# A change to a kernel

A Trainium2 kernel in Tile for eight cores. Each change is traced through the code before it is run; then its result is given, and at the end why.

## The inputs

From the reference program:

~~~python
kernel_name = 'mk_xattn_ffn_d2_seqx_r4_dc2b4e'
~~~

The reference program's inputs, by name, type and shape, before any split over the cores:

~~~text
x: bfloat16 [8, 256, 256]
ctx_1024: bfloat16 [8, 256, 256]
L0_xattn_Wq: bfloat16 [256, 256]
L0_xattn_bq: bfloat16 [256]
L0_xattn_Wk: bfloat16 [256, 256]
L0_xattn_bk: bfloat16 [256]
L0_xattn_Wv: bfloat16 [256, 256]
L0_xattn_bv: bfloat16 [256]
L0_xattn_Wo: bfloat16 [256, 256]
L0_xattn_bo: bfloat16 [256]
L0_ffn_router_weight: bfloat16 [8, 256]
L0_ffn_w1: bfloat16 [8, 512, 256]
L0_ffn_w2: bfloat16 [8, 256, 256]
L1_xattn_Wq: bfloat16 [256, 256]
L1_xattn_bq: bfloat16 [256]
L1_xattn_Wk: bfloat16 [256, 256]
L1_xattn_bk: bfloat16 [256]
L1_xattn_Wv: bfloat16 [256, 256]
L1_xattn_bv: bfloat16 [256]
L1_ffn_router_w: bfloat16 [8, 256]
L1_ffn_actor_w1: bfloat16 [50, 256]
L1_ffn_actor_b1: bfloat16 [50]
L1_ffn_actor_w2: bfloat16 [6, 50]
L1_ffn_actor_b2: bfloat16 [6]
L1_ffn_gate_w: bfloat16 [8, 672, 256]
L1_ffn_up_w: bfloat16 [8, 672, 256]
L1_ffn_down_w: bfloat16 [8, 256, 672]
~~~

## The kernel

This version passes the check below.

~~~python
import concourse.bass as bass
from concourse import mybir
from concourse.masks import make_identity
BF = mybir.dt.bfloat16
H16 = mybir.dt.float16
F = mybir.dt.float32
A = mybir.ActivationFunctionType
AX = mybir.AxisListType
OP = mybir.AluOpType
EPS = 1e-5
RG = [list(range(8))]
def input_shard_spec():
    b = ("core_a", "core_b", "hbm")
    return {"x": (b, None, None), "ctx_1024": (b, None, None)}
def kernel(tc, ins, outs):
    nc = tc.nc
    from contextlib import ExitStack
    with ExitStack() as es:
        cst = es.enter_context(tc.sbuf_pool(name="cst", bufs=1))
        class Stream:
            pass
        S = []
        for t in range(2):
            st = Stream()
            st.t = t
            st.wk = es.enter_context(tc.sbuf_pool(name=f"wk{t}", bufs=1))
            st.wk4 = es.enter_context(tc.sbuf_pool(name=f"wq{t}", bufs=8))
            st.lg = es.enter_context(tc.psum_pool(name=f"plg{t}", bufs=1))
            S.append(st)
        U = [es.enter_context(tc.psum_pool(name=f"pun{i}", bufs=1)) for i in range(4)]
        tr = es.enter_context(tc.psum_pool(name="ptr", bufs=1))
        pfl = es.enter_context(tc.psum_pool(name="pfl", bufs=1))
        es.enter_context(tc.manual_schedule())
        busy = [None, None]
        used = [0, 0, 0, 0, 0]
        def bank(pool, name, dt=F, own2=False):
            if isinstance(pool, int):
                own = [0, 1] if pool == 0 else [2, 3]
                if busy[1 - pool] is None and not own2:
                    own = [0, 1, 2, 3]
                i = min(own, key=lambda j: used[j])
                used[4] += 1
                used[i] = used[4]
                pool = U[i]
            return pool.tile([128, 512 if dt == F else 1024], dt, tag="b", name=name)
        def full(name):
            ap = ins[name]
            return ap[tuple(slice(None) for _ in ap.shape)]
        def fl2(ap):
            return ap.rearrange("p a b -> p (a b)")
        W = {}
        P0, P1 = "L0_xattn_", "L1_xattn_"
        def mkw(key, eng):
            W[key] = cst.tile([128, 3, 256], BF, name=key)
            eng.memset(W[key][:, 2, :], 0.0)
        def loadw(key, bias, eng, eng2):
            t = W[key]
            eng.dma_start(out=t[:, 0:2, :], in_=full(key).rearrange("(k p) n -> p k n", p=128))
            eng2.dma_start(out=t[0:1, 2, :], in_=full(bias).unsqueeze(0))
        ident1 = cst.tile([128, 1], H16, name="ident1")
        nc.gpsimd.memset(ident1[:], 1.0)
        zer = cst.tile([128, 128], H16, name="zer")
        nc.vector.memset(zer[:], 1.0)
        flb = [None]
        def fill(n, cols=128):
            if flb[0] is None:
                flb[0] = bank(pfl, "flb")
            for _ in range(n):
                nc.tensor.matmul(flb[0][:, 0:cols], zer[:], zer[:, 0:cols], start=True, stop=True, skip_group_check=True)
        ident = cst.tile([128, 128], H16, name="ident")
        make_identity(nc, ident[:])
        xb = cst.tile([128, 2, 256], BF, name="xb")
        ctxT = cst.tile([128, 2, 256], BF, name="ctxT")
        nc.sync.dma_start_transpose(out=ctxT[:], in_=full("ctx_1024").rearrange("o s h -> (o s) h"))
        nc.scalar.dma_start(out=xb[:], in_=full("x").rearrange("o (t p) h -> p (o t) h", p=128))
        VA = {}
        for l in range(2):
            VA[l] = cst.tile([128, 2, 16, 17], H16, name=f"VA{l}")
            nc.gpsimd.memset(VA[l][:, :, :, 16:17], 1.0)
        for k in ("Wk", "Wq", "Wv", "Wo"):
            mkw(P0 + k, nc.gpsimd)
        loadw(P0 + "Wk", P0 + "bk", nc.scalar, nc.gpsimd)
        loadw(P0 + "Wq", P0 + "bq", nc.scalar, nc.gpsimd)
        loadw(P0 + "Wv", P0 + "bv", nc.sync, nc.gpsimd)
        loadw(P0 + "Wo", P0 + "bo", nc.sync, nc.gpsimd)
        ones = cst.tile([128, 256], BF, name="ones")
        mhalf = cst.tile([128, 1], F, name="mhalf")
        nc.vector.memset(mhalf[:], -0.5)
        QW, KW, KT = {}, {}, {}
        for l in range(2):
            KW[l] = cst.tile([128, 3, 16, 32], BF, name=f"WkP{l}")
            QW[l] = cst.tile([128, 3, 16, 32], BF, name=f"WqP{l}")
        nc.vector.memset(KW[0][:], 0.0)
        nc.vector.memset(QW[0][:], 0.0)
        nc.vector.memset(ones[:], 1.0)
        w1T, w2T, gT, uT, dT = [], [], [], [], []
        w1f = full("L0_ffn_w1").rearrange("e i h -> (e i) h")
        w2f = full("L0_ffn_w2").rearrange("e h i -> (e h) i")
        gf = full("L1_ffn_gate_w").rearrange("e i h -> (e i) h")
        uf = full("L1_ffn_up_w").rearrange("e i h -> (e i) h")
        df = full("L1_ffn_down_w").rearrange("e h i -> (e h) i")
        def ldT(lst, name, shape, src):
            t = cst.tile(shape, BF, name=f"{name}{len(lst)}")
            nc.sync.dma_start_transpose(out=t[:], in_=src)
            lst.append(t)
        for c in range(4):
            ldT(w1T, "w1T", [128, 2, 1024], w1f[c * 1024:(c + 1) * 1024, :])
            if c % 2 == 0:
                ldT(w2T, "w2T", [128, 2, 1024], w2f[c * 512:c * 512 + 1024, :])
        for c in range(4):
            ldT(gT, "gT", [128, 2, 1344], gf[c * 1344:(c + 1) * 1344, :])
            ldT(uT, "uT", [128, 2, 1344], uf[c * 1344:(c + 1) * 1344, :])
            ldT(dT, "dT", [128, 5, 512], df[c * 512:(c + 1) * 512, 0:640])
        def prep_pads(l, eng, nm):
            dst = (KW if nm == "k" else QW)[l]
            eng.tensor_copy(dst[:, :, :, 0:16], W[f"L{l}_xattn_W{nm}"][:].rearrange("p k (h d) -> p k h d", d=16))
            eng.memset(dst[0:1, 2, :, 16:17], 4.0 if nm == "k" else (-3.0, -4.0)[l])
        def kv_k(l, pool, gp, dve=False):
            if gp == 0:
                KT[l] = cst.tile([128, 4, 256], H16, name=f"KT{l}")
            pt = bank(pool, "kps")
            for gi in range(2):
                g = gp * 2 + gi
                for k in range(3):
                    nc.tensor.matmul(pt[:, gi * 256:(gi + 1) * 256], fl2(KW[l][:, k, 4 * g:4 * g + 4, :]), ctxT[:, k, :] if k < 2 else ones[:], start=(k == 0), stop=(k == 2))
                    if gi * 3 + k < 5:
                        yield
            o = fl2(KT[l][:, 2 * gp:2 * gp + 2, :])
            if dve:
                nc.vector.tensor_scalar(out=o, in0=pt[:], scalar1=0.25, scalar2=None, op0=OP.mult)
            else:
                nc.scalar.activation(o, pt[:], A.Copy, scale=0.25)
            yield
        def kv_v(l, pool):
            va = VA[l]
            pt = bank(pool, "vps")
            for kb in range(2):
                for k in range(3):
                    nc.tensor.matmul(pt[:, kb * 256:(kb + 1) * 256], ctxT[:, k, kb * 128:(kb + 1) * 128] if k < 2 else ones[:, 0:128], W[f"L{l}_xattn_Wv"][:, k, :], start=(k == 0), stop=(k == 2))
                    if kb * 3 + k < 5:
                        yield
            nc.vector.tensor_copy(va[:, :, :, 0:16], pt[:].rearrange("p (k h d) -> p k h d", k=2, d=16))
            yield
        def kv1():
            flb[0] = None
            yield from kv_k(1, pfl, 0, True)
            yield from kv_k(1, pfl, 1, True)
            yield from kv_v(1, pfl)
            yield
            prep_router()
            yield
            while True:
                fill(2)
                yield
        tab = ["exp"]
        tiny = cst.tile([128, 1], F, name="tiny")
        def table(name):
            if tab[0] != name:
                nc.scalar.activation(tiny[:], mhalf[:], A.Exp if name == "exp" else A.Silu)
                tab[0] = name
        def evac(o, i, dve):
            if dve:
                nc.vector.tensor_copy(o, i)
            else:
                nc.scalar.activation(o, i, A.Copy)
        rcs = cst.tile([128, 2, 2, 16], F, name="rcs")
        flag = cst.tile([1, 1], mybir.dt.int32, name="flag")
        def safe():
            ok = cst.tile([128, 2, 2, 16], F, name="ok")
            okl = cst.tile([128, 2, 2, 16], F, name="okl")
            for l, lo, hi in ((0, 0.005, 6e4), (1, 0.005, 6e4)):
                nc.vector.tensor_scalar(out=okl[:, l], in0=rcs[:, l], scalar1=1 / hi, scalar2=None, op0=OP.is_gt)
                nc.vector.scalar_tensor_tensor(out=ok[:, l], in0=rcs[:, l], scalar=1 / lo, in1=okl[:, l], op0=OP.is_lt, op1=OP.mult)
            yield
            om = cst.tile([128, 1], F, name="om")
            nc.vector.tensor_reduce(out=om[:], in_=ok[:].rearrange("p a b c -> p (a b c)"), axis=AX.X, op=OP.min)
            omh = cst.tile([128, 1], H16, name="omh")
            nc.vector.tensor_copy(omh[:], om[:])
            yield
            fp = bank(tr, "flagps")
            nc.tensor.matmul(fp[0:1, 0:1], omh[:], ident1[:], start=True, stop=True)
            yield
            nc.vector.tensor_scalar(out=flag[:], in0=fp[0:1, 0:1], scalar1=-1.0, scalar2=128.0, op0=OP.mult, op1=OP.add)
            yield
        def g_max(l, s):
            q1 = s.q1
            nm = s.wk.tile([128, 16, 32], H16, name="nm")
            nc.vector.memset(nm[:], 0.0)
            for gp in range(2):
                for j in range(4):
                    r = slice(32 * j, 32 * j + 32)
                    sb = bank(s.t, "smax")
                    for gi in range(2):
                        nc.tensor.matmul(sb[:, gi * 256:(gi + 1) * 256], q1[r, 2 * gp + gi, :], KT[l][r, 2 * gp + gi, :], start=True, stop=True)
                    h0 = 8 * gp + j
                    nc.vector.tensor_reduce(out=nm[:, h0:h0 + 5:4, 16], in_=sb[:].rearrange("p (g s) -> p g s", g=2), axis=AX.X, op=OP.max, negate=True)
                    yield 0.6
            pt = bank(tr, "nmT", H16)
            for g in range(4):
                nc.tensor.transpose(pt[:, g * 128:(g + 1) * 128], fl2(nm[:, 4 * g:4 * g + 4, :]), ident[:])
            s.q1 = s.wk.tile([128, 4, 128], H16, name="q2")
            nc.vector.tensor_tensor(out=fl2(s.q1[:]), in0=fl2(q1[:]), in1=pt[:, 0:512], op=OP.add)
            yield 0.6
        def g_ln(s, src, tag, dve=False, tb=None):
            wk = s.wk
            st = wk.tile([128, 6], F, name="st")
            mv = wk.tile([128, 2], F, name="mv")
            nc.vector.bn_stats(st[:], src)
            yield 0.45
            nc.vector.bn_aggr(mv[:], st[:])
            rstd = wk.tile([128, 1], F, name="rstd")
            nc.vector.tensor_scalar(out=mv[:, 1:2], in0=mv[:, 1:2], scalar1=EPS, scalar2=None, op0=OP.add)
            nc.gpsimd.tensor_tensor(out=rstd[:], in0=mv[:, 1:2], in1=mhalf[:], op=OP.pow)
            yield 0.95
            xn = wk.tile([128, 256], H16, name="xn")
            nc.vector.tensor_scalar(out=xn[:], in0=src, scalar1=mv[:, 0:1], scalar2=rstd[:], op0=OP.subtract, op1=OP.mult)
            yield 0.4
            pt = bank(tb or tr, "xTps", H16)
            for k in range(2):
                nc.tensor.transpose(pt[:, k * 128:(k + 1) * 128], xn[:, k * 128:(k + 1) * 128], ident[:])
            s.hT = wk.tile([128, 2, 128], H16, name="hT" + tag)
            evac(fl2(s.hT[:]), pt[:, 0:256], dve)
            yield 0.7
        def g_q(l, s, dve=False):
            qps = bank(tr, "qps")
            for g in range(4):
                for k in range(3):
                    nc.tensor.matmul(qps[:, g * 128:(g + 1) * 128], fl2(QW[l][:, k, 4 * g:4 * g + 4, :]), s.hT[:, k, :] if k < 2 else ones[:, 0:128], start=(k == 0), stop=(k == 2))
            s.q1 = s.wk.tile([128, 4, 128], H16, name="q1")
            evac(fl2(s.q1[:]), qps[:], dve)
            yield 1.4
        def g_attn(l, s, ahead, side=None, npc=3):
            ops = s.ops = bank(s.lg, "ops")
            q1, sbs, Es = s.q1, {}, {}
            def scores(b):
                gp, j = b // 4, b % 4
                r = slice(32 * j, 32 * j + 32)
                sb = sbs[b] = bank(s.t, "st", own2=(l == 1))
                for kb in range(2):
                    for gi in range(2):
                        g, c = 2 * gp + gi, (kb * 2 + gi) * 128
                        nc.tensor.matmul(sb[:, c:c + 128], KT[l][r, g, kb * 128:(kb + 1) * 128], q1[r, g, :], start=True, stop=True)
            for b in range(ahead):
                scores(b)
            yield 0.4
            for b in range(8):
                gp, j = b // 4, b % 4
                E = s.wk4.tile([128, 2, 2, 128], H16, name="E")
                nc.scalar.activation(E[:].rearrange("p a b c -> p (a b c)"), sbs[b][:], A.Exp)
                if b + ahead < 8:
                    scores(b + ahead)
                elif busy[1 - s.t] is None and side is None:
                    fill(4)
                if side is not None:
                    for _ in range(npc):
                        next(side, None)
                elif busy[1 - s.t] is None:
                    fill(4)
                for gi in range(2):
                    h = 8 * gp + 4 * gi + j
                    for kb in range(2):
                        nc.tensor.matmul(ops[:, h * 17:h * 17 + 17], E[:, kb, gi, :], VA[l][:, kb, h, :], start=(b == 0 and gi == 0 and kb == 0), stop=(kb == 1), skip_group_check=True)
                yield 0.5
        def g_norm(l, s, src, dve=False):
            wk = s.wk
            ov = s.ops[:, 0:272].rearrange("p (h d) -> p h d", d=17)
            rc = rcs[:, l, s.t, :]
            nc.vector.reciprocal(rc, ov[:, :, 16])
            yield 0.3
            rcb = rc.unsqueeze(2).to_broadcast([128, 16, 16])
            xo = wk.tile([128, 256], F, name=f"xo{l}")
            cx = wk.tile([128, 256], H16 if l == 0 else F, name=f"cx{l}")
            nc.vector.tensor_tensor(out=cx[:].rearrange("p (h d) -> p h d", d=16), in0=ov[:, :, 0:16], in1=rcb, op=OP.mult)
            if l == 0:
                yield 0.5
                pt = bank(tr, "cTps", H16)
                for k in range(2):
                    nc.tensor.transpose(pt[:, k * 128:(k + 1) * 128], cx[:, k * 128:(k + 1) * 128], ident[:])
                cT = wk.tile([128, 2, 128], H16, name="cT")
                evac(fl2(cT[:]), pt[:, 0:256], dve)
                yield 0.8
                po = bank(tr, "wops")
                for k in range(3):
                    nc.tensor.matmul(po[:, 0:256], cT[:, k, :] if k < 2 else ones[:, 0:128], W["L0_xattn_Wo"][:, k, :], start=(k == 0), stop=(k == 2))
                nc.vector.tensor_tensor(out=xo[:], in0=po[:, 0:256], in1=src, op=OP.add)
                yield 0.8
            else:
                nc.vector.tensor_tensor(out=xo[:], in0=cx[:], in1=src, op=OP.add)
                yield 0.8
            s.x = xo[:]
        rT, aT, dL = [], {}, []
        tri = cst.tile([128, 8, 8], F, name="tri")
        rwn = cst.tile([8, 2, 256], BF, name="rwn")
        aw1n = cst.tile([50, 256], BF, name="aw1n")
        aw2n = cst.tile([6, 50], BF, name="aw2n")
        dn = cst.tile([128, 2, 8, 32], BF, name="dn")
        identb = cst.tile([128, 128], BF, name="identb")
        b1z = cst.tile([128, 56], BF, name="b1z")
        def loads2():
            g = nc.gpsimd
            g.dma_start(out=rwn[:, 0, :], in_=full("L0_ffn_router_weight"))
            g.dma_start(out=rwn[:, 1, :], in_=full("L1_ffn_router_w"))
            g.dma_start(out=aw1n[:], in_=full("L1_ffn_actor_w1"))
            g.dma_start(out=aw2n[:], in_=full("L1_ffn_actor_w2"))
            for k in "kvq":
                mkw(P1 + "W" + k, g)
                loadw(P1 + "W" + k, P1 + "b" + k, g, g)
            g.memset(tri[:], 0.0)
            for e in range(1, 8):
                g.memset(tri[:, e, 0:e], 1.0)
            g.memset(KW[1][:], 0.0)
            prep_pads(1, g, "k")
            g.memset(QW[1][:], 0.0)
            g.memset(b1z[:], 0.0)
        def loads3():
            g = nc.gpsimd
            prep_pads(1, g, "q")
            for b in range(2):
                g.dma_start(out=dn[:, b], in_=df[:, 640:672].rearrange("(e b p) i -> b p e i", b=2, p=128)[b])
            g.dma_start(out=b1z[0:1, 0:50], in_=full("L1_ffn_actor_b1").unsqueeze(0))
            g.dma_start(out=b1z[0:1, 50:56], in_=full("L1_ffn_actor_b2").unsqueeze(0))
        def prep_router():
            pt = bank(tr, "rwps", BF)
            for l in range(2):
                for k in range(2):
                    nc.tensor.transpose(pt[:, (2 * l + k) * 8:(2 * l + k) * 8 + 8], rwn[:, l, k * 128:(k + 1) * 128], identb[0:8, 0:8])
            for k in range(2):
                nc.tensor.transpose(pt[:, 64 + 64 * k:64 + 64 * k + 50], aw1n[:, k * 128:(k + 1) * 128], identb[0:50, 0:50])
            nc.tensor.transpose(pt[0:50, 256:262], aw2n[:], identb[0:6, 0:6])
            r = cst.tile([128, 4, 8], BF, name="rT")
            nc.vector.tensor_copy(fl2(r[:]), pt[:, 0:32])
            rT.append(r)
            a1 = cst.tile([128, 2, 50], BF, name="a1T")
            nc.vector.tensor_copy(a1[:], pt[:, 64:192].rearrange("p (k a) -> p k a", k=2)[:, :, 0:50])
            a2 = cst.tile([50, 6], BF, name="a2T")
            nc.vector.tensor_scalar(out=a2[:], in0=pt[0:50, 256:262], scalar1=0.5, scalar2=None, op0=OP.mult)
            aT["1"], aT["2"] = a1, a2
        def prep_dl():
            pt = bank(tr, "dlps", BF)
            for gq in range(2):
                for b in range(2):
                    nc.tensor.transpose(pt[:, (gq * 2 + b) * 128:(gq * 2 + b) * 128 + 128], fl2(dn[:, b, 4 * gq:4 * gq + 4, :]), identb[:])
            d = cst.tile([128, 2, 256], BF, name="dL")
            nc.vector.tensor_copy(fl2(d[:]), pt[:, 0:512])
            dL.append(d)
        def g_router(l, s):
            wk, hT = s.wk, s.hT
            lp = bank(tr, "lps")
            for k in range(2):
                nc.tensor.matmul(lp[:, 0:8], hT[:, k, :], rT[0][:, 2 * l + k, :], start=(k == 0), stop=(k == 1))
            lg = wk.tile([128, 8], F, name="lg")
            nc.vector.tensor_copy(lg[:], lp[:, 0:8])
            yield
            if l == 1:
                ap = bank(tr, "aps")
                for k in range(2):
                    nc.tensor.matmul(ap[0:50, 0:128], aT["1"][:, k, :], hT[:, k, :], start=(k == 0), stop=False)
                nc.tensor.matmul(ap[0:50, 0:128], b1z[:, 0:50], ones[:, 0:128], start=False, stop=True)
            m8 = wk.tile([128, 1], F, name="m8")
            nc.vector.tensor_reduce(out=m8[:], in_=lg[:], axis=AX.X, op=OP.max)
            gt = wk.tile([128, 8, 8], F, name="gt")
            eq = wk.tile([128, 8, 8], F, name="eq")
            lj = lg[:].unsqueeze(1).to_broadcast([128, 8, 8])
            le = lg[:].unsqueeze(2).to_broadcast([128, 8, 8])
            nc.vector.tensor_tensor(out=eq[:], in0=lj, in1=le, op=OP.is_equal)
            nc.vector.tensor_tensor(out=gt[:], in0=lj, in1=le, op=OP.is_gt)
            nc.gpsimd.tensor_tensor(out=eq[:], in0=eq[:], in1=tri[:], op=OP.mult)
            nc.gpsimd.tensor_tensor(out=gt[:], in0=gt[:], in1=eq[:], op=OP.add)
            ld = wk.tile([128, 8], F, name="ld")
            nc.vector.tensor_scalar(out=ld[:], in0=lg[:], scalar1=m8[:], scalar2=None, op0=OP.subtract)
            yield
            th = wk.tile([128, 8], F, name="th")
            nc.scalar.activation(th[:], ld[:], A.Tanh, scale=0.5)
            if l == 1:
                ax = wk.tile([50, 128], F, name="ax")
                nc.vector.tensor_copy(ax[:], ap[0:50, 0:128])
                a2 = wk.tile([50, 128], F, name="a2")
                nc.gpsimd.tensor_tensor(out=a2[:], in0=ax[:], in1=ax[:], op=OP.mult)
                nc.gpsimd.tensor_scalar(out=a2[:], in0=a2[:], scalar1=0.044715, scalar2=1.0, op0=OP.mult, op1=OP.add)
                nc.gpsimd.tensor_tensor(out=a2[:], in0=a2[:], in1=ax[:], op=OP.mult)
            yield
            dd = wk.tile([128, 8], F, name="dd")
            rk = wk.tile([128, 8], F, name="rk")
            nc.vector.tensor_scalar(out=dd[:], in0=th[:], scalar1=-1.0, scalar2=1.0, op0=OP.mult, op1=OP.add)
            nc.vector.tensor_reduce(out=rk[:], in_=gt[:], axis=AX.X, op=OP.add)
            nc.vector.reciprocal(dd[:], dd[:])
            yield
            ex = wk.tile([128, 8], F, name="ex")
            nc.vector.scalar_tensor_tensor(out=ex[:], in0=th[:], scalar=1.0, in1=dd[:], op0=OP.add, op1=OP.mult)
            cb = wk.tile([128, 8], F, name="cb")
            sm = wk.tile([128, 1], F, name="sm")
            rsm = wk.tile([128, 1], F, name="rsm")
            sc = wk.tile([128, 8], F, name="sc")
            if l == 0:
                yield
                nc.vector.scalar_tensor_tensor(out=cb[:], in0=rk[:], scalar=1.5, in1=ex[:], op0=OP.is_lt, op1=OP.mult)
                yield
                nc.vector.tensor_reduce(out=sm[:], in_=cb[:], axis=AX.X, op=OP.add)
                nc.vector.reciprocal(rsm[:], sm[:])
                nc.vector.tensor_scalar(out=sc[:], in0=cb[:], scalar1=rsm[:], scalar2=None, op0=OP.mult)
                s.sc = sc
                return
            nc.scalar.activation(a2[:], a2[:], A.Tanh, scale=0.7978845608028654)
            yield
            nc.vector.tensor_reduce(out=sm[:], in_=ex[:], axis=AX.X, op=OP.add)
            ag = wk.tile([50, 128], H16, name="ag")
            nc.vector.scalar_tensor_tensor(out=ag[:], in0=a2[:], scalar=1.0, in1=ax[:], op0=OP.add, op1=OP.mult)
            al = wk.tile([128, 8], F, name="al")
            nc.gpsimd.memset(al[:], -1e30)
            nc.vector.reciprocal(rsm[:], sm[:])
            yield
            ap = bank(tr, "alps")
            nc.tensor.matmul(ap[:, 0:6], ag[:], aT["2"][:], start=True, stop=False)
            nc.tensor.matmul(ap[:, 0:6], ones[:, 0:128], b1z[:, 50:56], start=False, stop=True)
            yield
            nc.vector.tensor_scalar(out=al[:, 0:6], in0=ap[:, 0:6], scalar1=-30.0, scalar2=30.0, op0=OP.max, op1=OP.min)
            yield
            mx = wk.tile([128, 8], F, name="mx")
            mi = wk.tile([128, 8], mybir.dt.uint32, name="mi")
            nc.vector.max(mx[:], al[:])
            nc.vector.max_index(mi[:], mx[:], al[:])
            yield
            kf = wk.tile([128, 1], F, name="kf")
            nc.vector.tensor_copy(kf[:], mi[:, 0:1])
            nc.vector.scalar_tensor_tensor(out=cb[:], in0=rk[:], scalar=kf[:], in1=ex[:], op0=OP.is_le, op1=OP.mult)
            nc.vector.tensor_scalar(out=sc[:], in0=cb[:], scalar1=rsm[:], scalar2=None, op0=OP.mult)
            s.sc = sc
            yield
            scr = wk.tile([128, 8, 32], H16, name="scr")
            nc.gpsimd.tensor_copy(scr[:], sc[:].unsqueeze(2).to_broadcast([128, 8, 32]))
            yield
            yield
            bp = bank(tr, "bp")
            for gq in range(2):
                nc.tensor.matmul(bp[:, gq * 128:gq * 128 + 128], fl2(scr[:, 4 * gq:4 * gq + 4, :]), ident[:], start=True, stop=True)
            yield
            s.sbc = wk.tile([128, 256], H16, name="sbc")
            nc.scalar.activation(s.sbc[:], bp[:, 0:256], A.Copy)
        yfree = []
        def ybank(s, l):
            if l == 0:
                s.yb = pfl if s.yb is s.lg else s.lg
                if s.yb is pfl:
                    flb[0] = None
                return bank(s.yb, "y")
            if not yfree:
                yfree.extend([S[0].lg, pfl])
            if s.yb is not None:
                yfree.append(s.yb)
            s.yb = yfree.pop(0)
            if s.yb is pfl:
                flb[0] = None
            return bank(s.yb, "y")
        def mgu(l, e, b):
            if l == 0:
                c = (e % 2) * 512 + b * 128
                w = w1T[e // 2]
                return [w[:, k, c:c + 128] for k in range(2)], [w[:, k, c + 256:c + 384] for k in range(2)], w2T[e // 4][:, b, (e % 4) * 256:(e % 4) * 256 + 256]
            c, ei = e // 2, e % 2
            o = ei * 672 + b * 128
            return [gT[c][:, k, o:o + 128] for k in range(2)], [uT[c][:, k, o:o + 128] for k in range(2)], dT[c][:, b, ei * 256:ei * 256 + 256]
        def act(s_, ps, tanh):
            a = s_.wk4.tile([128, 256], H16, name="a")
            s = s_.wk4.tile([128, 256], H16, name="s")
            if not tanh:
                nc.scalar.activation(s[:], ps[:, 0:256], A.Silu)
                nc.vector.tensor_tensor(out=a[:], in0=s[:], in1=ps[:, 256:512], op=OP.mult)
            else:
                nc.scalar.activation(s[:], ps[:, 0:256], A.Tanh, scale=0.5)
                p = s_.wk4.tile([128, 256], H16, name="p")
                nc.vector.scalar_tensor_tensor(out=p[:], in0=s[:], scalar=1.0, in1=ps[:, 0:256], op0=OP.add, op1=OP.mult)
                nc.vector.scalar_tensor_tensor(out=a[:], in0=p[:], scalar=0.5, in1=ps[:, 256:512], op0=OP.mult, op1=OP.mult)
            return a
        def g_units(l, s, dst):
            hT, src = s.hT, s.x
            rg = g_router(l, s)
            next(rg)
            nbk = 2 if l == 0 else 5
            lag = 2
            s.sc = None
            s.yb = None
            if l == 1 and s.t == 1:
                yfree.append(s.lg)
            blocks = [(e, b) for e in range(8) for b in range(nbk)]
            nu = len(blocks) // 2
            acc = s.wk.tile([128, 256], F, name="acc")
            As, wss, pend = {}, {}, []
            y = [None]
            def down(u):
                for ii in range(2):
                    e, b = blocks[2 * u + ii]
                    if b == 0:
                        y[0] = ybank(s, l)
                    nc.tensor.matmul(y[0][:, 0:256], As[u][:, ii * 128:ii * 128 + 128], wss[u][ii][2], start=(b == 0), stop=(b == nbk - 1))
                    if b == nbk - 1:
                        last = l == 0 and e == 7
                        while s.sc is None:
                            next(rg)
                        nc.vector.scalar_tensor_tensor(out=dst if last else acc[:], in0=y[0][:, 0:256], scalar=s.sc[:, e:e + 1], in1=src if e == 0 else acc[:], op0=OP.mult, op1=OP.add)
            for u in range(nu):
                ps = bank(s.t, "gu")
                ws = wss[u] = [mgu(l, *blocks[2 * u + ii]) for ii in range(2)]
                for wi in range(2):
                    for ii in range(2):
                        c = wi * 256 + ii * 128
                        for k in range(2):
                            nc.tensor.matmul(ps[:, c:c + 128], ws[ii][wi][k], hT[:, k, :], start=(k == 0), stop=(k == 1))
                As[u] = act(s, ps, tab[0] == "exp")
                next(rg, None)
                pend.append(u)
                for _ in range(2):
                    if len(pend) > (lag if s.sc is not None else 5):
                        down(pend.pop(0))
                yield (0.8 if l == 0 else 0.7)
                if s.sc is None:
                    next(rg, None)
            for _ in rg:
                pass
            if l == 1:
                ps = bank(s.t, "gul")
                for gq in range(2):
                    for ei in range(4):
                        e = 4 * gq + ei
                        c, o = e // 2, (e % 2) * 672 + 640
                        r = slice(32 * ei, 32 * ei + 32)
                        for wi, w in enumerate((gT, uT)):
                            sl = slice(wi * 256 + gq * 128, wi * 256 + gq * 128 + 128)
                            for k in range(2):
                                nc.tensor.matmul(ps[r, sl], w[c][:, k, o:o + 32], hT[:, k, :], start=(k == 0), stop=(k == 1), tile_position=(0, 32 * ei), skip_group_check=True)
                a = act(s, ps, tab[0] == "exp")
                a2 = s.wk.tile([128, 256], H16, name="aL")
                nc.vector.tensor_tensor(out=a2[:], in0=a[:], in1=s.sbc[:], op=OP.mult)
            for u in pend:
                down(u)
            if l == 1:
                yy = ybank(s, l)
                for gq in range(2):
                    nc.tensor.matmul(yy[:, 0:256], a2[:, gq * 128:gq * 128 + 128], dL[0][:, gq, :], start=(gq == 0), stop=(gq == 1))
                nc.vector.tensor_tensor(out=dst, in0=yy[:, 0:256], in1=acc[:], op=OP.add)
            else:
                s.x = dst
            yield 0.8
        mine = cst.tile([128, 2, 256], BF, name="mine")
        every = cst.tile([128, 8, 512], BF, name="every")
        def wide(s, g):
            busy[s.t] = "wide"
            yield from g
            busy[s.t] = None
        def chain(s, g):
            for d in g:
                if busy[1 - s.t] is None:
                    fill(int(NFC * d))
                yield d
        NFC = 10
        def seg(*gens):
            clk = [0.0] * len(gens)
            live = [True] * len(gens)
            while live[0]:
                i = min((i for i in range(len(gens)) if live[i]), key=lambda i: clk[i])
                try:
                    clk[i] += next(gens[i])
                except StopIteration:
                    live[i] = False
        def cat(*gens):
            for g in gens:
                yield from g() if callable(g) else g
        def slow(g):
            for _ in g:
                yield 1.5
        def do(f):
            def g():
                f()
                return
                yield
            return g
        A_, B_ = S
        fill(70)
        lnA, lnB = g_ln(A_, xb[:, 0, :], "a", True), g_ln(B_, xb[:, 1, :], "a", True, B_.lg)
        next(lnA)
        next(lnB)
        next(lnA)
        next(lnB)
        prep_pads(0, nc.vector, "k")
        next(lnA)
        for _ in kv_k(0, U[0], 0):
            pass
        next(lnA)
        prep_pads(0, nc.vector, "q")
        for _ in kv_k(0, U[1], 1):
            pass
        next(lnB)
        for _ in kv_v(0, U[2]):
            pass
        for _ in g_q(0, A_):
            pass
        loads2()
        next(lnB)
        nc.vector.tensor_copy(identb[:], ident[:])
        fill(8)
        def rest():
            for _ in range(2):
                yield
            prep_router()
        x2 = [s.wk.tile([128, 256], F, name="x2") for s in S]
        g = wide(A_, g_attn(0, A_, 3))
        next(g)
        for _ in g_q(0, B_, True):
            pass
        for _ in g:
            pass
        ca = cat(lambda: chain(A_, g_norm(0, A_, xb[:, 0, :], True)), lambda: chain(A_, g_ln(A_, A_.x, "m", True)))
        cb_ = wide(B_, g_attn(0, B_, 3, kv1()))
        seg(cb_, ca)
        table("silu")
        loads3()
        cb_ = cat(lambda: chain(B_, g_norm(0, B_, xb[:, 1, :])), lambda: chain(B_, g_ln(B_, B_.x, "m")))
        seg(ca, cb_)
        ua = wide(A_, g_units(0, A_, x2[0][:]))
        seg(ua, cb_)
        for _ in cb_:
            pass
        ca = cat(lambda: chain(A_, g_ln(A_, A_.x, "a")), do(lambda: table("exp")), lambda: chain(A_, g_q(1, A_)), lambda: wide(A_, g_attn(1, A_, 2)),
                 lambda: chain(A_, g_norm(1, A_, A_.x)), do(prep_dl), lambda: chain(A_, g_ln(A_, A_.x, "m")))
        ub = wide(B_, g_units(0, B_, x2[1][:]))
        seg(ub, ca)
        cb_ = cat(lambda: chain(B_, g_ln(B_, B_.x, "a")), lambda: chain(B_, g_q(1, B_)), lambda: wide(B_, g_attn(1, B_, 2)),
                  do(lambda: table("silu")), lambda: chain(B_, g_norm(1, B_, B_.x)), lambda: chain(B_, g_ln(B_, B_.x, "m")))
        seg(ca, cb_)
        ua = wide(A_, g_units(1, A_, mine[:, 0, :]))
        sf = safe()
        seg(cb_, ua)
        ub = wide(B_, g_units(1, B_, mine[:, 1, :]))
        seg(ub, ua, slow(sf))
        for _ in ua:
            pass
        fv = nc.values_load(flag[0:1, 0:1], min_val=0, max_val=128)
        with tc.If(fv > 0):
            busy[0] = busy[1] = "again"
            tab[0] = "exp"
            for s in S:
                yfree.clear()
                s.x = xb[:, s.t, :]
                for l in range(2):
                    dst = x2[s.t][:] if l == 0 else mine[:, s.t, :]
                    for f in (lambda: g_ln(s, s.x, "a"), lambda: g_q(l, s), lambda: g_max(l, s), lambda: g_attn(l, s, 1),
                              lambda: g_norm(l, s, s.x), lambda: g_ln(s, s.x, "m"), lambda: g_units(l, s, dst)):
                        for _ in f():
                            pass
        mf = mine[:].rearrange("p t h -> p (t h)")
        with tc.collective(replica_groups=RG, shared_outs=[every[:]], sems=1) as cc:
            (recv,) = cc.sems
            inc = cc.remote_dma_broadcast_einops(every[:], mf, remote_sem=recv, repeat="R p f -> S p R f")
            cc.wait_inc(recv, inc, acquire=[every[:]])
        o = outs[0][:, :, :].rearrange("r (t p) h -> p r t h", p=128)
        ev = every[:].rearrange("p r (t h) -> p r t h", t=2)
        for t in range(2):
            (nc.sync if t == 0 else nc.scalar).dma_start(out=o[:, :, t, :], in_=ev[:, :, t, :])
~~~

## The check

Each version is built for the chip and then run in the instruction-level simulator with its race detector on. The run must end, and the outputs must be finite and agree with the reference within bounds. A version can fail by a data race, a semaphore race, a deadlock, NaN or inf, wrong values, a read of memory that it has not written, or a refusal by the build. The simulator fills memory that was never written with NaN and refuses most reads of bytes that still belong to an earlier tile. Tile gives a tile its slot at its first write; tiles of one tag take their slots in the order in which the code first writes them, while other ready work may be reordered; a deadlock over slots is found when the kernel is built. The race detector takes semaphore waits and drains, with what follows from them, as order. Queue order serves between TensorE's matmuls and transposes, except in the row-tile case below; on another engine it does not order a compute instruction's write after an earlier compute instruction's read, whatever the distance. It also counts as data races, when nothing orders them, two engines on one PSUM bank and 32-partition quadrant, reads included; two matmuls from different row tiles of one tiling mode into one bank and quadrant; and two Pool instructions in which different Q7 cores both read or both write the same 16 partitions, the cores being counted from each operand's start partition. A wait on an engine's compute instruction covers its earlier compute instructions. Most reads of SBUF or PSUM bytes last written under another tensor's name are refused, padding included.

## Change 1, to the kernel above

~~~diff
--- before.py
+++ after.py
@@ -24,7 +24,8 @@
             st = Stream()
             st.t = t
             st.wk = es.enter_context(tc.sbuf_pool(name=f"wk{t}", bufs=1))
-            st.wk4 = es.enter_context(tc.sbuf_pool(name=f"wq{t}", bufs=8))
+            st.wk4 = es.enter_context(tc.sbuf_pool(name=f"wq{t}", bufs=4))
+            st.wk8 = es.enter_context(tc.sbuf_pool(name=f"wr{t}", bufs=7))
             st.lg = es.enter_context(tc.psum_pool(name=f"plg{t}", bufs=1))
             S.append(st)
         U = [es.enter_context(tc.psum_pool(name=f"pun{i}", bufs=1)) for i in range(4)]
@@ -63,6 +64,8 @@
         nc.vector.memset(zer[:], 1.0)
         flb = [None]
         def fill(n, cols=128):
+            if flb[0] == "off":
+                return
             if flb[0] is None:
                 flb[0] = bank(pfl, "flb")
             for _ in range(n):
@@ -75,6 +78,8 @@
         nc.scalar.dma_start(out=xb[:], in_=full("x").rearrange("o (t p) h -> p (o t) h", p=128))
         VA = {}
         for l in range(2):
+            S[l].qb = cst.tile([128, 4, 4, 128], H16, name=f"qb{l}")
+            nc.vector.memset(S[l].qb[:].rearrange("p a b c -> p (a b c)"), 0.0)
             VA[l] = cst.tile([128, 2, 16, 17], H16, name=f"VA{l}")
             nc.gpsimd.memset(VA[l][:, :, :, 16:17], 1.0)
         for k in ("Wk", "Wq", "Wv", "Wo"):
@@ -142,10 +147,11 @@
             nc.vector.tensor_copy(va[:, :, :, 0:16], pt[:].rearrange("p (k h d) -> p k h d", k=2, d=16))
             yield
         def kv1():
-            flb[0] = None
+            flb[0] = "off"
             yield from kv_k(1, pfl, 0, True)
             yield from kv_k(1, pfl, 1, True)
             yield from kv_v(1, pfl)
+            flb[0] = None
             yield
             prep_router()
             yield
@@ -183,23 +189,20 @@
             nc.vector.tensor_scalar(out=flag[:], in0=fp[0:1, 0:1], scalar1=-1.0, scalar2=128.0, op0=OP.mult, op1=OP.add)
             yield
         def g_max(l, s):
-            q1 = s.q1
             nm = s.wk.tile([128, 16, 32], H16, name="nm")
             nc.vector.memset(nm[:], 0.0)
-            for gp in range(2):
-                for j in range(4):
-                    r = slice(32 * j, 32 * j + 32)
-                    sb = bank(s.t, "smax")
-                    for gi in range(2):
-                        nc.tensor.matmul(sb[:, gi * 256:(gi + 1) * 256], q1[r, 2 * gp + gi, :], KT[l][r, 2 * gp + gi, :], start=True, stop=True)
-                    h0 = 8 * gp + j
-                    nc.vector.tensor_reduce(out=nm[:, h0:h0 + 5:4, 16], in_=sb[:].rearrange("p (g s) -> p g s", g=2), axis=AX.X, op=OP.max, negate=True)
-                    yield 0.6
+            q1 = s.wk.tile([128, 512], F, name="q1")
+            nc.vector.tensor_copy(q1[:], s.qps[:])
+            for h in range(16):
+                sb = bank(s.t, "smax")
+                nc.tensor.matmul(sb[:, 0:256], s.qb[:, h // 4, h % 4, :], KT[l][:, h // 4, :], start=True, stop=True)
+                nc.vector.tensor_reduce(out=nm[:, h, 16:17], in_=sb[:, 0:256], axis=AX.X, op=OP.max, negate=True)
+                yield 0.6
             pt = bank(tr, "nmT", H16)
             for g in range(4):
                 nc.tensor.transpose(pt[:, g * 128:(g + 1) * 128], fl2(nm[:, 4 * g:4 * g + 4, :]), ident[:])
-            s.q1 = s.wk.tile([128, 4, 128], H16, name="q2")
-            nc.vector.tensor_tensor(out=fl2(s.q1[:]), in0=fl2(q1[:]), in1=pt[:, 0:512], op=OP.add)
+            nc.vector.tensor_tensor(out=q1[:], in0=q1[:], in1=pt[:, 0:512], op=OP.add)
+            spread(s, q1, True)
             yield 0.6
         def g_ln(s, src, tag, dve=False, tb=None):
             wk = s.wk
@@ -221,45 +224,44 @@
             s.hT = wk.tile([128, 2, 128], H16, name="hT" + tag)
             evac(fl2(s.hT[:]), pt[:, 0:256], dve)
             yield 0.7
-        def g_q(l, s, dve=False):
+        def spread(s, ps, dve):
+            for j in range(4):
+                r = slice(32 * j, 32 * j + 32)
+                evac(s.qb[r, :, j, :], ps[r, 0:512].rearrange("p (g t) -> p g t", t=128), j % 2 == 0 if dve is None else dve)
+        def g_q(l, s, dve=None):
             qps = bank(tr, "qps")
             for g in range(4):
                 for k in range(3):
                     nc.tensor.matmul(qps[:, g * 128:(g + 1) * 128], fl2(QW[l][:, k, 4 * g:4 * g + 4, :]), s.hT[:, k, :] if k < 2 else ones[:, 0:128], start=(k == 0), stop=(k == 2))
-            s.q1 = s.wk.tile([128, 4, 128], H16, name="q1")
-            evac(fl2(s.q1[:]), qps[:], dve)
+            s.qps = qps
+            spread(s, qps, dve)
             yield 1.4
         def g_attn(l, s, ahead, side=None, npc=3):
             ops = s.ops = bank(s.lg, "ops")
-            q1, sbs, Es = s.q1, {}, {}
+            sbs = {}
             def scores(b):
-                gp, j = b // 4, b % 4
-                r = slice(32 * j, 32 * j + 32)
+                g, kb = b // 2, b % 2
                 sb = sbs[b] = bank(s.t, "st", own2=(l == 1))
-                for kb in range(2):
-                    for gi in range(2):
-                        g, c = 2 * gp + gi, (kb * 2 + gi) * 128
-                        nc.tensor.matmul(sb[:, c:c + 128], KT[l][r, g, kb * 128:(kb + 1) * 128], q1[r, g, :], start=True, stop=True)
+                nc.tensor.matmul(sb[:], KT[l][:, g, kb * 128:(kb + 1) * 128], s.qb[:, g, :, :].rearrange("p j t -> p (j t)"), start=True, stop=True)
             for b in range(ahead):
                 scores(b)
             yield 0.4
             for b in range(8):
-                gp, j = b // 4, b % 4
-                E = s.wk4.tile([128, 2, 2, 128], H16, name="E")
-                nc.scalar.activation(E[:].rearrange("p a b c -> p (a b c)"), sbs[b][:], A.Exp)
+                g, kb = b // 2, b % 2
+                E = s.wk4.tile([128, 4, 128], H16, name="E")
+                nc.scalar.activation(fl2(E[:]), sbs[b][:], A.Exp)
                 if b + ahead < 8:
                     scores(b + ahead)
-                elif busy[1 - s.t] is None and side is None:
+                elif busy[1 - s.t] is None:
                     fill(4)
                 if side is not None:
                     for _ in range(npc):
                         next(side, None)
                 elif busy[1 - s.t] is None:
-                    fill(4)
-                for gi in range(2):
-                    h = 8 * gp + 4 * gi + j
-                    for kb in range(2):
-                        nc.tensor.matmul(ops[:, h * 17:h * 17 + 17], E[:, kb, gi, :], VA[l][:, kb, h, :], start=(b == 0 and gi == 0 and kb == 0), stop=(kb == 1), skip_group_check=True)
+                    fill(2)
+                for j in range(4):
+                    h = 4 * g + j
+                    nc.tensor.matmul(ops[:, h * 17:h * 17 + 17], E[:, j, :], VA[l][:, kb, h, :], start=(b == 0 and j == 0), stop=(kb == 1), skip_group_check=True)
                 yield 0.5
         def g_norm(l, s, src, dve=False):
             wk = s.wk
@@ -343,6 +345,19 @@
             d = cst.tile([128, 2, 256], BF, name="dL")
             nc.vector.tensor_copy(fl2(d[:]), pt[:, 0:512])
             dL.append(d)
+        def bcast(s):
+            sch = s.wk.tile([128, 8], H16, name="sch")
+            nc.vector.tensor_copy(sch[:], s.sc[:])
+            yield
+            sb8 = s.wk.tile([128, 8, 128], H16, name="sb8")
+            for hf in range(2):
+                bp = bank(tr, "bps")
+                for ei in range(4):
+                    nc.tensor.matmul(bp[:, ei * 128:(ei + 1) * 128], sch[:, hf * 4 + ei:hf * 4 + ei + 1].to_broadcast([128, 128]), ident[:], start=True, stop=True)
+                nc.scalar.activation(fl2(sb8[:, hf * 4:hf * 4 + 4, :]), bp[:], A.Copy)
+                yield
+            s.sb8 = sb8
+            yield
         def g_router(l, s):
             wk, hT = s.wk, s.hT
             lp = bank(tr, "lps")
@@ -399,6 +414,7 @@
                 nc.vector.reciprocal(rsm[:], sm[:])
                 nc.vector.tensor_scalar(out=sc[:], in0=cb[:], scalar1=rsm[:], scalar2=None, op0=OP.mult)
                 s.sc = sc
+                yield from bcast(s)
                 return
             nc.scalar.activation(a2[:], a2[:], A.Tanh, scale=0.7978845608028654)
             yield
@@ -425,7 +441,7 @@
             nc.vector.scalar_tensor_tensor(out=cb[:], in0=rk[:], scalar=kf[:], in1=ex[:], op0=OP.is_le, op1=OP.mult)
             nc.vector.tensor_scalar(out=sc[:], in0=cb[:], scalar1=rsm[:], scalar2=None, op0=OP.mult)
             s.sc = sc
-            yield
+            yield from bcast(s)
             scr = wk.tile([128, 8, 32], H16, name="scr")
             nc.gpsimd.tensor_copy(scr[:], sc[:].unsqueeze(2).to_broadcast([128, 8, 32]))
             yield
@@ -436,21 +452,6 @@
             yield
             s.sbc = wk.tile([128, 256], H16, name="sbc")
             nc.scalar.activation(s.sbc[:], bp[:, 0:256], A.Copy)
-        yfree = []
-        def ybank(s, l):
-            if l == 0:
-                s.yb = pfl if s.yb is s.lg else s.lg
-                if s.yb is pfl:
-                    flb[0] = None
-                return bank(s.yb, "y")
-            if not yfree:
-                yfree.extend([S[0].lg, pfl])
-            if s.yb is not None:
-                yfree.append(s.yb)
-            s.yb = yfree.pop(0)
-            if s.yb is pfl:
-                flb[0] = None
-            return bank(s.yb, "y")
         def mgu(l, e, b):
             if l == 0:
                 c = (e % 2) * 512 + b * 128
@@ -460,7 +461,7 @@
             o = ei * 672 + b * 128
             return [gT[c][:, k, o:o + 128] for k in range(2)], [uT[c][:, k, o:o + 128] for k in range(2)], dT[c][:, b, ei * 256:ei * 256 + 256]
         def act(s_, ps, tanh):
-            a = s_.wk4.tile([128, 256], H16, name="a")
+            a = s_.wk8.tile([128, 256], H16, name="a")
             s = s_.wk4.tile([128, 256], H16, name="s")
             if not tanh:
                 nc.scalar.activation(s[:], ps[:, 0:256], A.Silu)
@@ -476,27 +477,23 @@
             rg = g_router(l, s)
             next(rg)
             nbk = 2 if l == 0 else 5
-            lag = 2
-            s.sc = None
-            s.yb = None
-            if l == 1 and s.t == 1:
-                yfree.append(s.lg)
+            s.sc = s.sb8 = None
             blocks = [(e, b) for e in range(8) for b in range(nbk)]
             nu = len(blocks) // 2
-            acc = s.wk.tile([128, 256], F, name="acc")
-            As, wss, pend = {}, {}, []
-            y = [None]
+            As, wss = {}, {}
+            todo, pend = [], []
+            y = []
+            def scale(u):
+                a, e0, e1 = As[u], blocks[2 * u][0], blocks[2 * u + 1][0]
+                sb = s.sb8[:, e0:e0 + 1, :].to_broadcast([128, 2, 128]) if e0 == e1 else s.sb8[:, e0:e1 + 1, :]
+                a2 = s.wk8.tile([128, 2, 128], H16, name="a2s")
+                nc.gpsimd.tensor_tensor(out=a2[:], in0=a[:].rearrange("p (b t) -> p b t", b=2), in1=sb, op=OP.mult)
+                As[u] = a2
             def down(u):
+                if not y:
+                    y.append(bank(s.lg, "y"))
                 for ii in range(2):
-                    e, b = blocks[2 * u + ii]
-                    if b == 0:
-                        y[0] = ybank(s, l)
-                    nc.tensor.matmul(y[0][:, 0:256], As[u][:, ii * 128:ii * 128 + 128], wss[u][ii][2], start=(b == 0), stop=(b == nbk - 1))
-                    if b == nbk - 1:
-                        last = l == 0 and e == 7
-                        while s.sc is None:
-                            next(rg)
-                        nc.vector.scalar_tensor_tensor(out=dst if last else acc[:], in0=y[0][:, 0:256], scalar=s.sc[:, e:e + 1], in1=src if e == 0 else acc[:], op0=OP.mult, op1=OP.add)
+                    nc.tensor.matmul(y[0][:, 0:256], As[u][:, ii, :], wss[u][ii][2], start=(u == 0 and ii == 0), stop=(l == 0 and u == nu - 1 and ii == 1))
             for u in range(nu):
                 ps = bank(s.t, "gu")
                 ws = wss[u] = [mgu(l, *blocks[2 * u + ii]) for ii in range(2)]
@@ -507,12 +504,17 @@
                             nc.tensor.matmul(ps[:, c:c + 128], ws[ii][wi][k], hT[:, k, :], start=(k == 0), stop=(k == 1))
                 As[u] = act(s, ps, tab[0] == "exp")
                 next(rg, None)
-                pend.append(u)
                 for _ in range(2):
-                    if len(pend) > (lag if s.sc is not None else 5):
+                    if pend and (len(pend) > 2 or len(todo) > 4):
                         down(pend.pop(0))
+                if s.sb8 is not None:
+                    for _ in range(2):
+                        if len(todo) > 0:
+                            scale(todo[0])
+                            pend.append(todo.pop(0))
+                todo.append(u)
                 yield (0.8 if l == 0 else 0.7)
-                if s.sc is None:
+                if s.sb8 is None:
                     next(rg, None)
             for _ in rg:
                 pass
@@ -528,17 +530,19 @@
                             for k in range(2):
                                 nc.tensor.matmul(ps[r, sl], w[c][:, k, o:o + 32], hT[:, k, :], start=(k == 0), stop=(k == 1), tile_position=(0, 32 * ei), skip_group_check=True)
                 a = act(s, ps, tab[0] == "exp")
+            for u in todo:
+                scale(u)
+                pend.append(u)
+            if l == 1:
                 a2 = s.wk.tile([128, 256], H16, name="aL")
                 nc.vector.tensor_tensor(out=a2[:], in0=a[:], in1=s.sbc[:], op=OP.mult)
             for u in pend:
                 down(u)
             if l == 1:
-                yy = ybank(s, l)
                 for gq in range(2):
-                    nc.tensor.matmul(yy[:, 0:256], a2[:, gq * 128:gq * 128 + 128], dL[0][:, gq, :], start=(gq == 0), stop=(gq == 1))
-                nc.vector.tensor_tensor(out=dst, in0=yy[:, 0:256], in1=acc[:], op=OP.add)
-            else:
-                s.x = dst
+                    nc.tensor.matmul(y[0][:, 0:256], a2[:, gq * 128:gq * 128 + 128], dL[0][:, gq, :], start=False, stop=(gq == 1))
+            nc.vector.tensor_tensor(out=dst, in0=y[0][:, 0:256], in1=src, op=OP.add)
+            s.x = dst
             yield 0.8
         mine = cst.tile([128, 2, 256], BF, name="mine")
         every = cst.tile([128, 8, 512], BF, name="every")
@@ -638,7 +642,6 @@
             busy[0] = busy[1] = "again"
             tab[0] = "exp"
             for s in S:
-                yfree.clear()
                 s.x = xb[:, s.t, :]
                 for l in range(2):
                     dst = x2[s.t][:] if l == 0 else mine[:, s.t, :]
~~~

### Trace

1. The diff, hunk by hunk.
 - `wk4` goes from 8 to 4 slots; new pool `wk8` has 7 slots per tag.
 - `fill` returns while `flb[0] == "off"`; `kv1` sets and clears that.
 - New `cst` tiles `qb0`/`qb1`, [128,4,4,128] H16, zeroed on DVE.
 - `g_max` works per head on `qb`, with an F32 `q1` copied from `s.qps`.
 - `spread` evacuates `qps` into the diagonal blocks of `qb`, on DVE and/or ACT.
 - `g_attn` scores use K=128, N=512; one batch is (g, kb), E is [128,4,128].
 - `bcast` is new: tiles `sch`, `sb8`, and two `bps` banks in `tr` (bufs=1, tag "b").
 - `g_router` runs `bcast` after `s.sc` in both layers.
 - `ybank` and `yfree` go; `g_units` gets `scale` on Pool and one `y` bank in `s.lg`.

2. Slots of `wk8`. Does any eighth `a` come before `scale(0)`? Number the router yields. For l=0: four common ones, y5, y6, then `bcast` y7 to y10, with `s.sb8` set on the way to y10. The initial `next(rg)` reaches y1, and each unit advances twice. Unit 4's in-loop step reaches y10, with five `a` tiles live. For l=1: y9 precedes `sc`, `bcast` gives y10 to y13, `sb8` being set on the way to y13. Unit 5's in-loop step reaches y12 and the step after its yield reaches y13. Unit 6 writes the seventh `a`, then scales 0 and 1; unit 7 reuses slot 0. Seven slots are exactly enough.

3. `a2s` slots. Unit 7 at l=1 has pend [0,1] and todo of 5, so both downs issue, then units 2 and 3 are scaled. Unit 8 adds two more. Pend stays at about four or fewer, below seven. The downs run from u=0 in FIFO order, so `start=(u == 0 and ii == 0)` comes first in the bank.

4. Space. Per stream, `wk4`+old tags held 8·2560 = 20480 bytes; now 4·2048 + 7·1024 = 15360. `qb` adds 4096 and `sb8` 2048, while `acc` goes. Growth is negligible.

5. Block-diagonal attention. `qb[r, :, j, :]` receives only rows 32j to 32j+31; the memset covers the rest, under the same tile. KT over 128 partitions against block j yields head 4g+j alone. The output [128,512] F32 is one bank. In `ops`, b=0, j=0 clears the bank's bits. kb=0 of each head then overwrites its 17 columns and kb=1 adds, since b = 2g+kb. By the Trainium skill's PSUM page a matmul without `first_mm` overwrites where the bit is clear. That closes.

6. `spread` with `dve=None`: DVE takes quadrants 0 and 2, ACT takes 1 and 3 of one bank. Do these collide? They are different quadrants, which the same page measured as clean. Operand partitions match on input and output.

7. `bcast` values. The stationary operand is `sch` with column step 0; multiplied with `ident` it gives out[m,n] = sch[n], so `sb8[:, e, t]` is the scale of token t on every partition. `scale` reads SBUF only, legal for Pool. For a crossing unit at l=1 (u=2: e0=0, e1=1) the slice has two experts; otherwise one is broadcast. fp16 rounding of the scales is about 5e-4 relative.

8. `flb`. `kv1` takes 18 steps for K and V with "off"; the 19th clears it. Batches 5 and 6 of B call `fill` while off; batch 7 opens a fresh `flb`. `pfl` has no other user afterwards. Closed.

9. `tr` has one slot. A tile written before a scheduling yield and read after it must see no other `tr` tile in between. The tiles that straddle are `aps`, `bp` and `flagps`. `bps` is written and copied within one step, but it can land between another tile's halves. Clocks must be run.

10. A's l=1 units, in `seg(cb_, ua)`. `seg(ub, ca)` ends with `ca` through batch 5 (7.3 against 7.2); the next seg leaves `cb_` through batch 0 (4.8 against 4.6). So `cb_` then reads 0.5 … 3.5, 3.8, 4.6, 5.05, 6.0, 6.4, 7.1, and its `xTps` in `tr` is written on the call at 6.4. Unit k of `ua` is called at 0.7k. `bp` is now written at unit 8 (5.6), `sbc` read at unit 9 (6.3). The order is 5.6, 6.0, 6.3, 6.4, so the read precedes `xTps`. No collision, narrowly.

11. B's l=1 units, in `seg(ub, ua, slow(sf))`. `safe` contains
 `fp = bank(tr, "flagps")`, its matmul, `yield`, then the `flag` tensor_scalar that reads `fp`.
 `slow` charges 1.5 per step: calls at 0 (ok), 1.5 (om), 3.0 (fp written), 4.5 (flag reads fp). So the `tr` slot is held from call 3.0 to call 4.5.
 `ub` calls: 0 gives y1, y2; 0.7 gives y3, y4; 1.4 gives y5, y6; 2.1 gives y7 (`alps` written), y8 (read); 2.8 gives y9, y10 (`sc`, `sch`).
 The call at 3.5 resumes with `if s.sb8 is None: next(rg)`, which is y11 and writes `bps` hf=0; unit 5's in-loop step is y12, hf=1.
 At 3.0 the clocks are ub 3.5, ua 3.5, sf 3.0, so `sf` writes `fp` first; then `ub` at 3.5 takes `bps` while `fp` is unread.
 Before the change, calls 3.5 and 4.2 ran only `scr` and an empty step, with `bp` at 4.9, after the `flag` read at 4.5.

12. Does that close a cycle? `bps` needs the slot of `fp`, released by the DVE read into `flag`, which the code issues at call 4.5. On PE, unit 5's gate/up matmuls follow `bps`. Their SILU runs on ACT, and then `nc.vector.tensor_tensor(out=a[:], in0=s[:], in1=ps[:, 256:512], ...)` comes on DVE, before `flag` in code order. The Trainium skill's PSUM page gives the VectorE queue as strict FIFO and matmuls as running in program order. So PE `bps` waits for DVE `flag`, which sits behind DVE `a` of unit 5, which waits for PE matmuls behind `bps`. `es.enter_context(tc.manual_schedule())` points to the code's order being kept. Only moving `flag` ahead of that DVE work would break the cycle.

13. The remaining place, the fallback under `tc.If`, runs each generator to its end, so no foreign `tr` tile intervenes; `qps` is read by `g_max` before `nmT` is allocated.

14. Weighing: values, slots of `wk8`, space and PSUM bits hold. The one fault is `bps` for stream B, first written between the write and the read of `flagps` in the single-slot pool `tr`. It follows from fixed build-time clocks, so it does not depend on run timing. The forecast is a slot deadlock, found when the kernel is built; the residual doubt is whether the builder could hoist the `flag` read.

Verdict before the run: it deadlocks (chance of passing: 12 in 100).

### Result

The version deadlocked.

~~~text
concourse.bass_interp.DeadlockException: Deadlock detected!
Tile bps_1893 (needed by I-1894, InstMatmult from kernel.py::356) is waiting for a slot of tag 'b' of pool 'ptr' (bufs=1); all of that tag's slots are held by flagps_1890.
If the tiles on a line above must be live at the same time, raise bufs= for their tag or give some of them another tag.
Core 0, ins I-1895, InstMatmult from kernel.py::356 deadlocked waiting for instruction I-1894, InstMatmult from kernel.py::356 to start in instruction I-1895
Core 0, ins I-1896, InstMatmult from kernel.py::356 deadlocked waiting for instruction I-1895, InstMatmult from kernel.py::356 to start in instruction I-1896
Core 0, ins I-1898, InstActivation from kernel.py::357 deadlocked waiting for instruction I-1894, InstMatmult from kernel.py::356 to complete in instruction I-1898
Core 0, ins I-1898, InstActivation from kernel.py::357 deadlocked waiting for instruction I-1896, InstMatmult from kernel.py::356 to complete in instruction I-1898
Core 0, ins I-1898, InstActivation from kernel.py::357 deadlocked waiting for instruction I-1897, InstMatmult 
~~~

## Trying a fix

Steps 11 and 12 of the trace found it: `bps_1893`, needed by I-1894, waits for tag 'b' of `ptr`, held by `flagps_1890`. The `yield` in `safe` leaves `fp` unread while `bcast` runs. The repair must put both accesses of `fp` in one step; `bcast` already does so.

~~~diff
--- before.py
+++ after.py
@@ -186,5 +186,4 @@
             fp = bank(tr, "flagps")
             nc.tensor.matmul(fp[0:1, 0:1], omh[:], ident1[:], start=True, stop=True)
-            yield
             nc.vector.tensor_scalar(out=flag[:], in0=fp[0:1, 0:1], scalar1=-1.0, scalar2=128.0, op0=OP.mult, op1=OP.add)
             yield
~~~

The read into `flag` now follows its matmul in the call at 3.0, so `bps` at 3.5 finds the slot released. Stream B's own straddling tiles, `aps` from 0 to 0.7 and `bp` from 5.6 to 6.3, lie elsewhere. No tile or slot is added. Recounting `a` and `a2s` gives at most seven and four live. The remaining risk is a hidden fault in the broadcast stationary operand of `bcast` or in values, which is judged modest. Chance of passing: 85 in 100.

The patched version passed the check.

The run confirms that `fp` read in the step that writes it frees the slot in time, and that values and the broadcast operand pass the check; the patched version was not run on a chip. The patch cures the fault and keeps the whole change. It gives up the slack between the `fp` matmul and the VectorE read. A smaller charge in `slow`, placing both calls between others' uses of `tr`, could serve too, so the "must" of the try, which asks for both accesses of `fp` in one step, is too strict; no run tested that.

## Why change 1 failed

The rule that decides the case comes from the check's text: a tile takes its slot at its first write, and with one slot it must wait for the release of the tile before it. Under `manual_schedule`, where each engine keeps the code's order, a release that the code issues later, behind work on its engine that depends on the waiting tile, never comes.

In the passing kernel `safe` had the same `yield`. What protected it was that the calls of stream B's units at 3.5 and 4.2 touched no `tr` tile, and `bp` came at 4.9, after the `flag` read at 4.5.

On a chip. The build stops while the instructions are being ordered, so no program exists and nothing reaches a chip.

The trace in hindsight. The forecast was right, by the right cause. Step 11 decided it, and its clocks hold when recounted, as do those of step 10.

Step 8 is false in "batch 7 opens a fresh `flb`": 18 side steps are spent in batches 0 to 5, so batch 6 takes steps 19 to 21, and the 21st, `fill(2)`, opens it. Nothing depends on this.

Step 12 inferred from the name `manual_schedule` that code order is kept; the result settles that the `flag` read was not moved ahead of the wait. Its "Only moving `flag` ahead" is too narrow as a list of cures, since a free bank for either tile would also break the cycle, but the patched version does move that read ahead. No second fault was named, and none showed.

To carry over. When a change adds tiles to a one-slot pool shared by interleaved generators, list every tile of that pool whose write and read lie on two sides of a `yield`. Then run the generators' clocks to see whether a new first write falls between them, with the waiting tile's instructions ahead of the releasing read.
